# A change to a kernel

A Trainium2 kernel in raw Bass. Each change is traced through the code before it is run; then its result is given, and at the end why.

## The inputs

The reference program's inputs, by name, type and shape:

~~~text
x: float32 [1354, 256]
adj: float32 [1354, 1354]
L0_gnn_Wq: float32 [256, 256]
L0_gnn_bq: float32 [256]
L0_gnn_Wk: float32 [256, 256]
L0_gnn_bk: float32 [256]
L0_gnn_Wv: float32 [256, 256]
L0_gnn_bv: float32 [256]
L1_gnn_W_sa: float32 [256, 256]
L1_gnn_a_sa: float32 [1, 512]
L1_gnn_W_gcnb: float32 [256, 256]
L1_gnn_b_gcnb: float32 [256]
L1_gnn_Wa: float32 [1, 512]
L1_gnn_ba: float32 [1]
L1_gnn_Wb: float32 [1, 512]
L1_gnn_bb: float32 [1]
L2_gnn_W: float32 [256, 256]
L2_gnn_b: float32 [256]
L3_gnn_W: float32 [256, 256]
L3_gnn_U: float32 [256, 256]
~~~

## The kernel

This version passes the check below. Parts that the changes do not touch are left out, as marked.

~~~python
from contextlib import ExitStack
import concourse.bass as bass
from concourse import mybir
ALU = mybir.AluOpType
ACT = mybir.ActivationFunctionType
F32 = mybir.dt.float32
F32R = mybir.dt.float32r
AX_X = mybir.AxisListType.X
P = 128
N = 1354
D = 256
C = D // P
NB = -(-N // P)
NP = NB * P
LAST = N - (NB - 1) * P
W = D + 2
WA = D + 4
BANK = 512
SCORE_CHUNKS = [(0, 452), (452, 452), (904, N - 904)]
PAIRS = (NB + 1) // 2
XB = 3
PER_BANK = 4
P_CHUNKS = [(b * BANK, min((b + 1) * BANK, N)) for b in range(XB)]
# ... lines 24 to 29 stand in the diff
def graph_layers_kernel(nc, x, adj, adjT, wq, wk, wvT, wsa, wgcn, w2, w3, w3T, u3T, asa, cols, rows, eye, out):
    with ExitStack() as ctx:
        def sb(name, shape, dt=F32):
            return ctx.enter_context(nc.sbuf_tensor(name, shape, dt))
        def ps(name, shape):
            return ctx.enter_context(nc.psum_tensor(name, shape, F32))
        def sem(name):
            return ctx.enter_context(nc.semaphore(name))
        def f(ap):
            return ap.bitcast(F32)
        def tiles(ap):
            return ap.rearrange("p (t m) -> p t m", m=P)
        x_sb = sb("x_sb", [P, NB, D])
# ... lines 43 to 65 left out
        bq_rep = sb("bq_rep", [P, C, P])
# ... lines 67 to 72 left out
        pt_lo = sb("pt_lo", [P, NP], F32R)
        at_hi = sb("at_hi", [P, NP], F32R)
        at_lo = sb("at_lo", [P, NP], F32R)
# ... lines 76 to 81 stand in the diff
        mv = sb("mv", [P, 2])
        veps = sb("veps", [P, 1])
        mhalf = sb("mhalf", [P, 1])
        negmean = sb("negmean", [P, 1])
        mr_all = sb("mr_all", [P, NB, 2])
# ... lines 87 to 92 stand in the diff
        mr = sb("mr", [P, 1])
        nb = sb("nb", [P, 1])
        rowsum3 = sb("rowsum3", [P, 2, XB])
# ... lines 96 to 101 left out
        ral = sb("ral", [P, 3])
# ... lines 103 to 107 left out
        slb = a_buf[0]
        s_pair = [s_buf, a_buf[1]]
# ... lines 110 to 119 left out
        t1_buf = vb_buf[:, 0, :]
        wq_sb, wk_sb, w3T_sb, u3T_sb, gq, uw = [
            adjT_sb[:, n // 2, (n % 2) * C * D:(n % 2 + 1) * C * D].rearrange("p (c n) -> p c n", c=C)
            for n in range(6)]
        bv_row, b2_row, bg_row, bab = rows_sb[:, 0:D], rows_sb[:, D:2 * D], rows_sb[:, 2 * D:3 * D], rows_sb[:, 3 * D:]
        bq_col, bk_col = cols_sb[:, 0, :], cols_sb[:, 1, :]
        ps_s = ps("ps_s", [P, 3, BANK])
        ps_x = ps("ps_x", [P, XB, BANK])
        ps_o = ps("ps_o", [P, BANK])
# ... lines 129 to 131 left out
        ps_xb = [ps_t[:, :], ps_s[:, 1, :]]
        ps_left = [ps_s[:, 2, :], ps_x[:, 2, :]]
        x_in = [sem(f"x_in{part}") for part in range(len(X_PARTS))]
        w_in, v_in, lw_in, adjT_in = (sem(n) for n in ("w_in", "v_in", "lw_in", "adjT_in"))
        w2_in, w3_in = sem("w2_in"), sem("w3_in")
        adj_in = [sem("adj_in0"), sem("adj_in1")]
        out_sent = sem("out_sent")
        passed = sem("passed")
        consts_set, pads_set, ident_in = sem("consts_set"), sem("pads_set"), sem("ident_in")
        prep_mm, prep_cp, prep_v = sem("prep_mm"), sem("prep_cp"), sem("prep_v")
        cols_in, wv_in, uw_set, gram_set = sem("cols_in"), sem("wv_in"), sem("uw_set"), sem("gram_set")
        w_hi_set, w_lo_set = sem("w_hi_set"), sem("w_lo_set")
        stats_done, mv_done, veps_set, ln_done = sem("stats_done"), sem("mv_done"), sem("veps_set"), sem("ln_done")
        z_done, zt_done, hhi_done, hlo_done = sem("z_done"), sem("zt_done"), sem("hhi_done"), sem("hlo_done")
        proj_done, biased = sem("proj_done"), sem("biased")
        vhi_done, vlo_done = sem("vhi_done"), sem("vlo_done")
        t_done, thi_done, tlo_done = sem("t_done"), sem("thi_done"), sem("tlo_done")
        scored, added, maxed, shifted, nb_done = (sem("scored"), sem("added"), sem("maxed"), sem("shifted"),
                                                  sem("nb_done"))
        exp_done, p_done, p_end_done, pt_done = sem("exp_done"), sem("p_done"), sem("p_end_done"), sem("pt_done")
        phi_done, plo_done, agg_done = sem("phi_done"), sem("plo_done"), sem("agg_done")
# ... lines 153 to 159 stand in the diff
        nonzero_done, deg_mm = sem("nonzero_done"), sem("deg_mm")
        phi1_done, plo1_done, ahi_done, alo_done = sem("phi1_done"), sem("plo1_done"), sem("ahi_done"), sem("alo_done")
        xa_done, xb_done, t1_done = sem("xa_done"), sem("xb_done"), sem("t1_done")
        zz_done, t2_done, ez_done = sem("zz_done"), sem("t2_done"), sem("ez_done")
        al_set, ral_done, sal_done, z1_done, th_done, half_done, counted = (
            sem(n) for n in ("al_set", "ral_done", "sal_done", "z1_done", "th_done", "half_done", "counted"))
        x1_added, deg_done, mask2_done, agg2_done, x2_added = (sem("x1_added"), sem("deg_done"), sem("mask2_done"),
                                                               sem("agg2_done"), sem("x2_added"))
        from_one = [agg_done, proj_done, x1_added, agg2_done, ln_done, mv_done, th_done, vlo_done, x_added, hlo_done,
                    t1_done, t2_done, zz_done, hi_used, hi1_used, ahi_used,
                    plo_done, rinv_done]
        def start_counts(eng, *sems):
            for s in sems:
                eng.sem_inc(s, 1)
        def wait(eng, s, value):
            if not (isinstance(value, int) and value <= 0):
                eng.wait_ge(s, value + 1 if any(s is t for t in from_one) else value)
        def wait_apart(eng, s, value):
# ... lines 178 to 189 stand in the diff
            return eng.matmul(out_ap, lhs[1], rhs[0], start=False, stop=last, skip_group_check=skip)
        block = ctx.enter_context(nc.Block())
        @block.sync
        def _(sp):
            def weight(dst, src, signal):
                sp.dma_start(dst, src.rearrange("(c p) n -> p c n", p=P)).then_inc(signal, 16)
            def x_part(part):
                b0, b1 = X_PARTS[part]
                sp.dma_start(x_sb[:, b0:b1, :],
                             x[b0 * P:b1 * P, :].rearrange("(b p) d -> p b d", p=P)).then_inc(x_in[part], 16)
            sp.dma_start(cols_sb[:, :, :], cols).then_inc(cols_in, 16)
            x_part(0)
            weight(wq_sb[:, :, :], wq, w_in)
# ... lines 203 to 205 left out
            sp.dma_start(ident[:, :], eye).then_inc(ident_in, 16)
            x_part(2)
            sp.wait_ge(pads_set, 1)
            sp.dma_start(x_sb[0:LAST, NB - 1, :], x[(NB - 1) * P:N, :]).then_inc(x_in[-1], 16)
            weight(w3T_sb[:, :, :], w3T, lw_in)
            weight(u3T_sb[:, :, :], u3T, lw_in)
            sp.dma_start(rows_sb[:, :], rows.partition_broadcast(P)).then_inc(v_in, 16)
            sp.dma_start(asa_sb[:, :, :], asa.partition_broadcast(P)).then_inc(v_in, 16)
            def adj_rows(i, u, half, a):
                base = 6 * a if u == 0 else 5 * a
                if a == 0:
                    if not isinstance(i, int) or i >= 2:
                        wait_apart(sp, added, 3 * i - 3)
                        wait_apart(sp, nonzero_done, i - 1)
                elif not isinstance(i, int) or i >= 2:
                    wait(sp, p_done, (XB - 1) * (i - 1))
                    wait_apart(sp, p_end_done, i - 1)
                sp.dma_start(a_buf[u][:, 0:N], adj[bass.ds(i * P, P), :]).then_inc(adj_in[u], 16)
            def adj_last(a):
                if a == 0:
                    wait(sp, added, 3 * (NB - 2))
                    wait(sp, nonzero_done, NB - 2)
                else:
                    wait(sp, p_done, (XB - 1) * (NB - 2))
                    wait(sp, p_end_done, NB - 2)
                sp.dma_start(a_buf[0][0:LAST, 0:N], adj[(NB - 1) * P:N, :]).then_inc(adj_in[0], 16)
# ... lines 232 to 234 left out
            weight(wg_sb[:, :, 0:D], wgcn, v_in)
            with sp.Fori(1, (NB - 1) // 2, 1) as k:
# ... lines 237 to 243 stand in the diff
            sp.dma_start(w2_sb, w2.rearrange("(c p) n -> p c n", p=P)).then_inc(w2_in, 16)
            sp.wait_ge(w_lo_set, 5)
            sp.dma_start(w3_sb, w3.rearrange("(c p) n -> p c n", p=P)).then_inc(w3_in, 16)
            sp.wait_ge(exp1_done, NB)
            adj_rows(0, 0, 0, 1)
            adj_rows(1, 1, 0, 1)
            with sp.Fori(1, (NB - 1) // 2, 1) as k:
# ... lines 251 to 253 left out
            def send(i):
                wait(sp, x_added, NB + i + 1)
                sp.dma_start(out[bass.ds(i * P, P), :], x_sb[:, i, :]).then_inc(out_sent, 16)
            with sp.Fori(0, NB - 1, 1) as i:
                send(i)
            wait(sp, x_added, 2 * NB)
            sp.dma_start(out[(NB - 1) * P:N, :], x_sb[0:LAST, NB - 1, :]).then_inc(out_sent, 16)
            sp.wait_ge(out_sent, 16 * NB)
        @block.gpsimd
        def _(pool):
            pool.memset(x_sb[64:P, NB - 1, :], 0.0).then_inc(pads_set, 1)
# ... lines 265 to 289 left out
            def count(i, rows):
                wait(pool, counted, i + 1)
                wait(pool, nonzero_done, i + 1)
                pool.tensor_tensor(cnt[0:rows, 0:N], f(cnt[0:rows, 0:N]), f(m_tmp[0:rows, 0:N]),
                                   ALU.add).then_inc(counted, 1)
            pool.memset(f(cnt[:, :]), 0.0).then_inc(counted, 1)
            count(0, P)
            wait(pool, z_done, NB)
            pool.wait_ge(v_in, 64)
            pool.tensor_tensor(x_sb[:, :, :], x_sb[:, :, :], bv_row.unsqueeze(1).broadcast_to((P, NB, D)),
                               ALU.add).then_inc(bv_added, 1)
            with pool.Fori(0, NB - 2, 1) as i:
                count(i + 1, P)
                ln(i, NB)
            count(NB - 1, LAST)
# ... lines 305 to 320 stand in the diff
                pool.tensor_tensor(at_lo[:, :], adjT_sb[:, i, :], f(at_hi[:, :]), ALU.subtract).then_inc(alo_done, 1)
            def add_half(i):
# ... lines 323 to 337 stand in the diff
                    ln(i - 1, 2 * NB)
                add_half(i)
            step1(0, 0)
            with pool.Fori(0, (NB - 5) // 2, 1) as k:
# ... lines 342 to 346 left out
            with pool.Fori(0, NB, 1) as i:
                ln(i, 3 * NB)
            def plus_eye(i, u, half_i):
                wait(pool, adj_in[u], 16 * (half_i + 1 + (6 if u == 0 else 5)))
                pool.tensor_tensor(a_buf[u][:, bass.ds(i * P, P)], a_buf[u][:, bass.ds(i * P, P)], ident[:, :],
                                   ALU.add).then_inc(eye_added, 1)
            def times_s(i, u):
                for b, (at, end) in enumerate(P_CHUNKS[:-1]):
                    wait(pool, exp_done, XB * (NB + i) + b + 1)
# ... lines 356 to 365 left out
            pool.tensor_tensor(a_buf[0][:, (NB - 1) * P:N], a_buf[0][:, (NB - 1) * P:N], ident[:, 0:LAST],
                               ALU.add).then_inc(eye_added, 1)
# ... lines 368 to 370 left out
        def _(act):
            start_counts(act, th_done, t1_done)
            def split_w(dst, src):
                act.activation(dst, src, ACT.Copy).then_inc(w_hi_set, 1)
            def h_hi_part(i, layer):
                wait(act, zt_done, layer * NB + i + 1)
                if layer in (1, 2) and i >= 3:
                    wait(act, proj_done, layer * NB + i - 2)
                act.activation(h_block(i, layer)[0], ps_x[:, i % 2, 0:D].rearrange("p (c n) -> p c n", c=C),
                               ACT.Relu).then_inc(hhi_done, 1)
            def z(i, layer):
                wait(act, ln_done, layer * NB + i + 1)
                if i >= 2:
# ... lines 384 to 392 stand in the diff
                    wait(act, biased, i + 1)
                    act.activation(v_hi[:, i, 0:D], vb_buf[:, u, :], ACT.Copy).then_inc(vhi_done, 1)
                else:
                    wait(act, proj_done, layer * NB + i + 1)
                    if layer == 1:
# ... lines 398 to 408 stand in the diff
                    if i + 2 < NB:
                        h_hi_part(i + 2, layer)
                    if i >= 1:
                        values(i - 1, layer)
                    if i + 4 < NB:
                        z(i + 4, layer)
            def t_hi_part(pair, n, a):
                wait(act, t_done, a * PAIRS + pair + 1)
                for c in range(C):
                    src = ps_t[:, c * D:c * D + n]
                    if a == 0:
                        ins = act.activation(t_hi[:, c, 0:n], src, ACT.Identity, bias=bqk[:, c:c + 1])
                    else:
                        ins = act.activation(t_hi[:, c, 0:n], src, ACT.Copy)
                ins.then_inc(thi_done, 1)
            def exp(i, u, a):
                wait(act, nb_done, a * NB + i + 1)
                wait(act, pt_done, XB * (a * NB + i))
                for b, (at, end) in enumerate(P_CHUNKS):
                    act.activation(p_buf[:, at:end], s_buf[:, at:end], ACT.Exp, bias=nb[:, 0:1],
                                   scale=1.0 if a else 2.0, accum_out=rowsum3[:, u, b:b + 1]).then_inc(exp_done, 1)
            def p_hi_part(i, a):
                for b in range(XB):
                    n = min(PER_BANK, NB - PER_BANK * b) * P
                    wait(act, pt_done, XB * (a * NB + i) + b + 1)
                    if b == 0:
                        wait(act, hi_used, a * NB + i)
                        wait(act, plo_done, XB * (a * NB + i))
                    act.activation(pt_hi[:, b * BANK:b * BANK + n], ps_x[:, b, 0:n], ACT.Copy).then_inc(phi_done, 1)
            def attention(a, after_first=None, before_last=None):
                exp(0, 0, a)
                if after_first:
                    after_first()
                with act.Fori(0, (NB - 3) // 2, 1) as k:
                    i = 2 * k
                    p_hi_part(i, a)
                    exp(i + 1, 1, a)
                    t_hi_part(k + 1, 2 * P, a)
                    p_hi_part(i + 1, a)
                    exp(i + 2, 0, a)
                p_hi_part(NB - 3, a)
# ... lines 450 to 468 stand in the diff
                wait(act, proj_done, NB)
                act.wait_ge(t_done, PAIRS)
# ... lines 471 to 479 stand in the diff
            def adj_hi(i):
# ... lines 481 to 489 stand in the diff
                wait(act, plo1_done, i)
                act.activation(pt_hi[:, :], s_pair[u][:, :], ACT.Exp, scale=-1.0 / TINY).then_inc(phi1_done, 1)
                act.activation(p_buf[:, :], s_pair[u][:, :], ACT.Exp, scale=-1.0 / TINY).then_inc(exp1_done, 1)
            def gate_exp(i):
                wait(act, zz_done, 2 * i + 2)
                wait(act, al_set, 2 * i)
                act.activation(ez[:, :], zzb[:, :], ACT.Exp, scale=-1.0).then_inc(ez_done, 1)
            def t1(i, u):
                wait(act, sal_done, i + 1)
                wait(act, z1_done, i)
                act.activation(t1_buf[:, :], ps_xa[u][:, 0:D], ACT.Copy, scale=sal[:, 0:1]).then_inc(t1_done, 1)
# ... lines 501 to 511 stand in the diff
                if inside or i + 1 < NB:
                    exp1(i + 1, 1 - u)
                t1(i, u)
                if inside or i + 2 < NB:
                    adj_hi(i + 2)
                tanh(i, u)
            step1(0, 0)
            with act.Fori(0, (NB - 3) // 2, 1) as k:
                step1(2 * k + 1, 1)
                step1(2 * k + 2, 0)
            step1(NB - 2, 1)
# ... lines 523 to 537 stand in the diff
        def _(dve):
            def split_w(dst, src, hi, n):
                dve.wait_ge(w_hi_set, n)
                dve.tensor_tensor(dst, src, f(hi), ALU.subtract).then_inc(w_lo_set, 1)
            def ln_stats(i, base):
                wait_apart(dve, mv_done, base + i)
                dve.bn_stats(stats[:, :], x_sb[:, i, :]).then_inc(stats_done, 1)
# ... lines 545 to 552 left out
            def bias(i):
                u = i % 2
                wait(dve, proj_done, 2 * NB + i + 1)
                wait(dve, vlo_done, 3 * NB + i - 1)
                dve.tensor_tensor(vb_buf[:, u, :], v_bank(i, 2)[:, 0:D], b2_row, ALU.add).then_inc(biased, 1)
            def v_lo_part(i, layer):
                u, bank = i % 2, v_bank(i, layer)
                if layer == 1:
                    wait(dve, vhi_done, NB + 2 * i + 1)
                    dve.tensor_tensor(g[1][:, i, :], ps_pair[u][:, 0:W], f(g[0][:, i, :]), ALU.subtract).then_inc(
                        vlo_done, 1)
                    wait(dve, vhi_done, NB + 2 * i + 2)
                    dve.tensor_scalar(right_all[:, bass.ds(i, 1)], bank[:, D:D + 1], TINY, None, ALU.mult)
                    dve.tensor_tensor(ext_all[:, i, :], bank[:, D + 1:D + 3], bab, ALU.add)
                    dve.tensor_tensor(v_lo[:, i, 0:D], bank[:, 0:D], f(v_hi[:, i, 0:D]),
                                      ALU.subtract).then_inc(vlo_done, 1)
                elif layer in (0, 3):
                    wait(dve, vhi_done, (4 * NB if layer else 0) + i + 1)
                    if layer == 0:
                        dve.tensor_scalar(r_all[:, i:i + 1], bank[:, D:D + 1], bqc[:, 0:1], None, ALU.add)
                    dve.tensor_tensor(v_lo[:, i, 0:D], bank[:, 0:D], f(v_hi[:, i, 0:D]),
                                      ALU.subtract).then_inc(vlo_done, 1)
                else:
# ... lines 576 to 584 stand in the diff
                    if i >= 1 and layer == 2:
                        bias(i - 1)
                    if i >= 1:
                        v_lo_part(i - 1, layer)
                    if i + 2 < NB:
                        h_lo_part(i + 2, layer)
            def t_lo_part(pair, n, a):
                wait(dve, thi_done, a * PAIRS + pair + 1)
                for c in range(C):
                    src = ps_t[:, c * D:c * D + n]
                    if a == 0:
                        ins = dve.scalar_tensor_tensor(out=t_lo[:, c, 0:n], in0=src, scalar=bqk[:, c:c + 1],
                                                       in1=f(t_hi[:, c, 0:n]), op0=ALU.add, op1=ALU.subtract)
                    else:
                        ins = dve.tensor_tensor(t_lo[:, c, 0:n], src, f(t_hi[:, c, 0:n]), ALU.subtract)
                ins.then_inc(tlo_done, 1)
# ... lines 601 to 659 left out
            def attention(a, after_first=None, before_last=None):
                mask_rows(0, 0, 0, a)
                add_adj(0, 0, 0, a)
                mask_rows(1, 1, 0, a)
                times_s(0, 0, a)
                if after_first:
                    after_first()
                if a == 0:
                    dve.wait_ge(bv_added, 1)
                with dve.Fori(0, (NB - 3) // 2, 1) as k:
                    i = 2 * k
                    p_lo_part(i, a)
                    add_adj(i + 1, 1, k, a)
                    mask_rows(i + 2, 0, k + 1, a)
                    t_lo_part(k + 1, 2 * P, a)
                    times_s(i + 1, 1, a)
                    add_out(i, 0, a)
                    p_lo_part(i + 1, a)
                    add_adj(i + 2, 0, k + 1, a)
                    mask_rows(i + 3, 1, k + 1, a)
                    times_s(i + 2, 0, a)
                    add_out(i + 1, 1, a)
                p_lo_part(NB - 3, a)
                add_adj(NB - 2, 1, (NB - 2) // 2, a)
                mask_rows(NB - 1, 0, (NB - 1) // 2, a)
                t_lo_part(PAIRS - 1, P, a)
                times_s(NB - 2, 1, a)
                add_out(NB - 3, 0, a)
                p_lo_part(NB - 2, a)
                add_adj(NB - 1, 0, (NB - 1) // 2, a)
                times_s(NB - 1, 0, a)
                add_out(NB - 2, 1, a)
                p_lo_part(NB - 1, a)
                if before_last:
                    before_last()
                add_out(NB - 1, 0, a)
            dve.memset(f(v_hi[:, :, D:D + 1]), 1.0)
            dve.memset(f(v_hi[:, :, D + 1:W]), 0.0)
            dve.memset(f(v_lo[:, :, D:W]), 0.0)
# ... lines 699 to 704 stand in the diff
            dve.tensor_copy(wg_sb[:, :, D:D + 1], cols_sb[:, 2, :].unsqueeze(2))
            dve.tensor_copy(wg_sb[:, :, D + 1:W], cols_sb[:, 4, :].unsqueeze(2))
            dve.tensor_copy(wsa_sb[:, :, D + 1:D + 2], cols_sb[:, 3, :].unsqueeze(2))
            dve.tensor_copy(wsa_sb[:, :, D + 2:D + 3], cols_sb[:, 5, :].unsqueeze(2))
            dve.memset(wsa_sb[:, :, D + 3:WA], 0.0).then_inc(prep_v, 1)
            start_counts(dve, rinv_done, plo_done, mv_done, vlo_done, x_added, hlo_done, t2_done, zz_done)
            def x_part_stats(part):
# ... lines 712 to 715 left out
                for i in range(b0, b1):
                    dve.bn_stats(x_stats[:, i, :], x_sb[:, i, :]).then_inc(stats_done, 1)
                for i in range(b0, b1):
                    dve.wait_ge(stats_done, i + 1)
                    dve.bn_aggr(mr_all[:, i, :], x_stats[:, i, :]).then_inc(mv_done, 1)
            x_part_stats(0)
# ... lines 722 to 734 stand in the diff
                            T_STEP + 1: lambda: t_lo_part(0, 2 * P, 0)})
            def weights1():
                dve.wait_ge(v_in, 64)
                for c in range(C):
                    for s in range(2):
                        dve.wait_ge(prep_v, 1 + 2 * c + s)
                        dve.tensor_tensor_reduce(vb_buf[:, s, :], wsa_sb[:, c, 0:D],
                                                 asa_sb[:, s, :], 1.0, 0.0, ALU.mult, ALU.add,
                                                 wlr[:, c, s:s + 1]).then_inc(prep_v, 1)
                dve.wait_ge(prep_v, 5)
# ... lines 745 to 750 stand in the diff
                split_w(wl_lo[:, :, :], wl_sb[:, :, :], wl_hi[:, :, :], 5)
            attention(0, weights1, ahead1)
            project_all(1)
            def masked(i, u):
                wait(dve, sums_done, i + 1)
                dve.scalar_tensor_tensor(out=s_pair[u][:, :], in0=adjT_sb[:, i, :], scalar=0.0, in1=s_pair[u][:, :],
                                         op0=ALU.is_equal, op1=ALU.add).then_inc(masked_done, 1)
            def leaky(i, u):
                wait(dve, masked_done, i + 1)
                dve.scalar_tensor_tensor(out=s_pair[u][:, :], in0=s_pair[u][:, :], scalar=0.01, in1=s_pair[u][:, :],
# ... lines 761 to 765 left out
            def gates_in(i, u):
                wait(dve, xb_done, i + 1)
# ... lines 768 to 774 stand in the diff
                wait(dve, xa_done, i + 1)
                wait(dve, ez_done, i + 1)
                wait(dve, ral_done, i)
                dve.tensor_scalar(al[:, 0:2], ez[:, :], 1.0, None, ALU.add).then_inc(al_set, 1)
                dve.tensor_scalar(al[:, 2:3], ps_xa[u][:, D:D + 1], EPS, None, ALU.add).then_inc(al_set, 1)
                wait(dve, al_set, 2 * i + 2)
                wait(dve, z1_done, i)
                dve.reciprocal(ral[:, :], al[:, :]).then_inc(ral_done, 1)
                wait(dve, ral_done, i + 1)
                wait(dve, t1_done, i)
                dve.tensor_tensor(sal[:, :], ral[:, 0:1], ral[:, 2:3], ALU.mult).then_inc(sal_done, 1)
# ... lines 786 to 792 stand in the diff
                ln_stats(i, 2 * NB)
            dve.wait_ge(adjT_in, 16)
# ... lines 795 to 812 left out
            with dve.Fori(0, (NB - 3) // 2, 1) as k:
                step1(2 * k + 1, 1)
# ... lines 815 to 820 stand in the diff
            dve.tensor_copy(deg[:, 0:NB - 1], ps_x[:, 2, 0:NB - 1])
            dve.tensor_copy(deg[0:LAST, NB - 1:NB], ps_x[0:LAST, 2, NB - 1:NB]).then_inc(deg_done, 1)
            dve.wait_ge(deg_done, 1)
            dve.reciprocal(rdeg[:, :], deg[:, :]).then_inc(deg_done, 1)
            project_all(2)
# ... lines 826 to 829 left out
            def out2(i, u):
                wait(dve, agg2_done, i + 1)
                dve.scalar_tensor_tensor(out=x_sb[:, i, :], in0=ps_pair[u][:, 0:D], scalar=rdeg[:, bass.ds(i, 1)],
                                         in1=x_sb[:, i, :], op0=ALU.mult, op1=ALU.add).then_inc(x2_added, 1)
# ... lines 834 to 838 left out
            with dve.Fori(0, (NB - 1) // 2, 1) as k:
                for u in range(2):
                    mask2(2 * k + u + 1, 1 - u)
# ... lines 842 to 847 stand in the diff
        @block.tensor
        def _(pe):
            start_counts(pe, agg_done, proj_done, agg2_done, hi_used, hi1_used, ahi_used)
            def weight_product(out_ap, lhsT, rhs):
                for m in range(C):
                    for c in range(C):
# ... lines 854 to 872 stand in the diff
                    wait(pe, hlo_done, layer * NB + i - 1)
                u = i % 2
# ... lines 875 to 880 stand in the diff
                if layer == 1 and i >= 2:
                    wait(pe, vlo_done, NB + 2 * (i - 1))
                elif layer != 1 and i >= 3:
                    wait(pe, vlo_done, {0: 0, 2: 3 * NB, 3: 4 * NB}[layer] + i - 2)
                hi, lo = h_block(i, layer)
                for c in range(C):
# ... lines 887 to 890 left out
                    if layer == 0:
                        ins = products(pe, bank[:, 0:W], h, wb, a, b)
                    elif layer == 1:
                        products(pe, bank[:, 0:WA], h, wa, a, b)
                        products(pe, ps_pair[u][:, 0:W], h, wb, a, b)
                        ins = products(pe, ps_left[u][:, 0:P], (wl_hi[:, c, :], wl_lo[:, c, :]), h, a, b)
                    elif layer == 2:
                        ins = products(pe, bank[:, 0:D], h, [w[:, 0:D] for w in wa], a, b)
                    else:
# ... lines 900 to 907 stand in the diff
                        transpose_z(i + 2, layer)
                    project(i, layer)
                    if i in others:
                        others[i]()
            def make_t(pair, at, n, a):
                wait(pe, tlo_done, a * PAIRS + pair)
                for m in range(C):
                    for c in range(C):
                        ins = products(pe, ps_t[:, m * D:m * D + n],
                                       (wa_hi[:, c, m * P:(m + 1) * P], wa_lo[:, c, m * P:(m + 1) * P]),
                                       (hT[0][:, c, bass.ds(at, n)], hT[1][:, c, bass.ds(at, n)]), c == 0, c == C - 1)
                ins.then_inc(t_done, 1)
            def score(i, u, pair, a):
                wait(pe, tlo_done, a * PAIRS + pair + 1)
                mine = slice(u * P, (u + 1) * P)
                for n, (at, size) in enumerate(SCORE_CHUNKS):
                    wait(pe, added, 3 * (a * NB + i - 1) + n + 1)
                    for c in range(C):
                        ins = products(pe, ps_s[:, n, 0:size], (t_hi[:, c, mine], t_lo[:, c, mine]),
                                       (hT[0][:, c, at:at + size], hT[1][:, c, at:at + size]), c == 0, c == C - 1)
                    ins.then_inc(scored, 1)
            def transpose_p(i, a):
                for b in range(XB):
                    if a == 0:
                        wait(pe, exp_done, XB * i + b + 1)
                    elif b < XB - 1:
                        wait(pe, p_done, (XB - 1) * i + b + 1)
                    else:
                        wait(pe, p_end_done, i + 1)
                    wait(pe, plo_done, XB * (a * NB + i - 1) + b + 1)
                    n = min(PER_BANK, NB - PER_BANK * b)
                    for t in range(n):
                        j = PER_BANK * b + t
                        ins = pe.transpose(ps_x[:, b, t * P:(t + 1) * P], p_buf[:, j * P:(j + 1) * P], ident[:, :])
                    ins.then_inc(pt_done, 1)
            def weighted(out_ap, p, v, wait_lo, hi_sem):
                for j in range(NB):
                    at = slice(j * P, (j + 1) * P)
                    pe.matmul(out_ap, p[0][:, at], v[0](j), start=(j == 0), stop=False)
                    ins = pe.matmul(out_ap, p[0][:, at], v[1](j), start=False, stop=False)
                ins.then_inc(hi_sem, 1)
                wait_lo()
# ... lines 950 to 961 stand in the diff
                    after_first()
                transpose_p(0, a)
                if a == 0:
                    pe.wait_ge(gram_set, 1)
                with pe.Fori(0, (NB - 3) // 2, 1) as k:
                    i = 2 * k
                    score(i + 1, 1, k, a)
                    make_t(k + 1, 2 * P * (k + 1), 2 * P, a)
                    aggregate(i, a)
                    transpose_p(i + 1, a)
                    score(i + 2, 0, k + 1, a)
                    aggregate(i + 1, a)
                    transpose_p(i + 2, a)
                score(NB - 2, 1, PAIRS - 2, a)
                make_t(PAIRS - 1, (NB - 1) * P, P, a)
                aggregate(NB - 3, a)
                transpose_p(NB - 2, a)
# ... lines 979 to 985 stand in the diff
            project_all(0, 1, {T_STEP: lambda: first_t(0)})
            pe.wait_ge(lw_in, 32)
            pe.wait_ge(prep_cp, 4)
            weight_product(ps_o, u3T_sb, w3T_sb)
# ... lines 990 to 996 stand in the diff
                wait(pe, ahi_done, i + 1)
                if later:
                    wait(pe, t2_done, i - 1)
                    wait(pe, zz_done, 2 * i - 2)
                weighted(ps_xb[u][:, 0:W], (at_hi, at_lo), (lambda j: g[0][:, j, :], lambda j: g[1][:, j, :]),
# ... lines 1002 to 1007 left out
            wait(pe, vlo_done, 3 * NB)
            aggregate1(0, 0)
            pe.wait_ge(counted, NB + 1)
            for j in range(NB):
                w = min(P, N - j * P)
                ins = pe.matmul(ps_x[0:w, 2, j:j + 1], f(cnt[:, j * P:j * P + w]), ones[:, :], start=True, stop=True)
            ins.then_inc(deg_mm, 1)
            aggregate1(1, 1)
# ... lines 1016 to 1025 stand in the diff
                        ins = pe.matmul(ps_pair[u][:, 0:D], m_buf[u][:, j * P:(j + 1) * P], part[:, j, 0:D],
# ... lines 1027 to 1033 stand in the diff
def kernel(**inputs):
    import numpy as _np
    import concourse.bacc as _bacc
# ... lines 1037 to 1063 left out
~~~

## The check

Each version is built for the chip and then run in the instruction-level simulator with its race detector on. The run must end, and the outputs must be finite and agree with the reference within bounds. A version can fail by a data race, a semaphore race, a deadlock, NaN or inf, wrong values, a read of memory that it has not written, or a refusal by the build. The simulator fills memory that was never written with NaN and refuses most reads of bytes that still belong to an earlier tile.

## Change 1, to the kernel above

~~~diff
--- before.py
+++ after.py
@@ -24,6 +24,7 @@
 X_PARTS = [(0, 3), (3, 7), (7, NB - 1)]
 EPS = 1e-5
 BIG = 3.0e38
+EARLY = NB - 3
 T_STEP = NB - 2
 TINY = 2.0 ** -60
 HALF_SCALE = 0.5 * D ** -0.5
@@ -76,6 +77,7 @@
         h_hi = sb("h_hi", [P, 3, C, P], F32R)
         h_lo = sb("h_lo", [P, 3, C, P], F32R)
         z_buf = sb("z_buf", [P, 2, D])
+        t2_buf = sb("t2_buf", [P, 2, D])
         th_buf = sb("th_buf", [P, D])
         vb_buf = sb("vb_buf", [P, 2, D])
         stats = sb("stats", [P, 6])
@@ -87,6 +89,7 @@
         right_all = sb("right_all", [P, NB])
         ext_all = sb("ext_all", [P, NB, 2])
         ones = sb("ones", [P, 1])
+        halves = sb("halves", [P, 1])
         r_all = sb("r_all", [P, NB])
         mx3 = sb("mx3", [P, 4])
         mx = sb("mx", [P, 1])
@@ -153,7 +156,7 @@
         hi_used, hi1_used, ahi_used = sem("hi_used"), sem("hi1_used"), sem("ahi_used")
         rinv_done, x_added = sem("rinv_done"), sem("x_added")
         rstd_set = sem("rstd_set")
-        bv_added, half_added, summed = sem("bv_added"), sem("half_added"), sem("summed")
+        bv_added, summed = sem("bv_added"), sem("summed")
         eye_added, mask3_done = sem("eye_added"), sem("mask3_done")
         sums_done, masked_done, leaky_done, exp1_done = (sem("sums_done"), sem("masked_done"), sem("leaky_done"),
                                                          sem("exp1_done"))
@@ -178,12 +181,6 @@
             wait(eng, s, value)
             if not isinstance(value, int):
                 eng.sem_inc(passed, 1)
-        def pairs(eng, count, step):
-            with eng.Fori(0, count // 2, 1) as k:
-                for u in range(2):
-                    step(2 * k + u, u, k)
-            if count % 2:
-                step(count - 1, 0, count // 2)
         def products(eng, out_ap, lhs, rhs, first, last, skip=False):
             eng.matmul(out_ap, lhs[0], rhs[0], start=first, stop=False, skip_group_check=skip)
             eng.matmul(out_ap, lhs[0], rhs[1], start=False, stop=False, skip_group_check=skip)
@@ -237,7 +234,7 @@
                 for u in range(2):
                     adj_rows(2 * k + u, u, k, 0)
             adj_last(0)
-            sp.wait_ge(prep_mm, 4)
+            sp.wait_ge(prep_mm, 5)
             sp.wait_ge(w_lo_set, 2)
             sp.dma_start(adjT_sb[:, :, :], adjT.rearrange("b p n -> p b n")).then_inc(adjT_in, 16)
             sp.wait_ge(w_lo_set, 2)
@@ -305,16 +302,12 @@
             pool.wait_ge(counted, NB + 1)
             for i in range(NB - 2, NB):
                 ln(i, NB)
-            wait(pool, z_done, 2 * NB)
-            pool.tensor_scalar(x_sb[:, :, :], x_sb[:, :, :], 0.5, None, ALU.add).then_inc(half_added, 1)
-            pool.wait_ge(half_added, 1)
-            def sums(i, u):
+            def sums(i, u, j0=0, j1=NB):
                 if not isinstance(i, int) or i >= 2:
                     wait(pool, exp1_done, i - 1)
-                pool.tensor_tensor(tiles(s_pair[u][:, :]),
-                                   slb[:, bass.ds(i * P, P)].unsqueeze(1).broadcast_to((P, NB, P)),
-                                   right_all[:, :].unsqueeze(2).broadcast_to((P, NB, P)),
-                                   ALU.add).then_inc(sums_done, 1)
+                return pool.tensor_tensor(tiles(s_pair[u][:, :])[:, j0:j1, :],
+                                          slb[:, bass.ds(i * P, P)].unsqueeze(1).broadcast_to((P, j1 - j0, P)),
+                                          right_all[:, j0:j1].unsqueeze(2).broadcast_to((P, j1 - j0, P)), ALU.add)
             def adj_lo(i):
                 wait(pool, xb_done, i)
                 wait(pool, ahi_done, i + 1)
@@ -323,15 +316,17 @@
                 wait(pool, half_done, i + 1)
                 pool.tensor_tensor(x_sb[:, i, :], x_sb[:, i, :], th_buf[:, :], ALU.add).then_inc(x1_added, 1)
             adj_lo(0)
+            wait(pool, vlo_done, NB + 2 * EARLY)
+            sums(0, 0, 0, EARLY)
             wait(pool, vlo_done, 3 * NB)
-            sums(0, 0)
-            sums(1, 1)
+            sums(0, 0, EARLY, NB).then_inc(sums_done, 1)
+            sums(1, 1).then_inc(sums_done, 1)
             adj_lo(1)
-            sums(2, 0)
+            sums(2, 0).then_inc(sums_done, 1)
             def step1(i, u):
                 inside = not isinstance(i, int)
                 if inside or i + 3 < NB:
-                    sums(i + 3, 1 - u)
+                    sums(i + 3, 1 - u).then_inc(sums_done, 1)
                 if inside or i + 2 < NB:
                     adj_lo(i + 2)
                 if inside or i >= 1:
@@ -384,9 +379,6 @@
                     wait(act, zt_done, layer * NB + i - 1)
                 act.activation(z_buf[:, i % 2, :], x_sb[:, i, :], ACT.Identity, bias=mr_all[:, i, 0:1],
                                scale=mr_all[:, i, 1:2]).then_inc(z_done, 1)
-            def project_ahead(layer):
-                z(0, layer)
-                z(1, layer)
             def values(i, layer):
                 u, bank = i % 2, v_bank(i, layer)
                 if layer == 2:
@@ -398,11 +390,12 @@
                         act.activation(slb[:, i * P:(i + 1) * P], ps_left[u][:, 0:P], ACT.Copy, scale=TINY)
                         act.activation(g[0][:, i, :], ps_pair[u][:, 0:W], ACT.Copy).then_inc(vhi_done, 1)
                     act.activation(v_hi[:, i, 0:D], bank[:, 0:D], ACT.Copy).then_inc(vhi_done, 1)
-            def project_all(layer, others={}):
+            def first_h(layer):
                 h_hi_part(0, layer)
                 z(2, layer)
                 h_hi_part(1, layer)
                 z(3, layer)
+            def project_all(layer, others={}):
                 for i in range(NB + 1):
                     if i in others:
                         others[i]()
@@ -450,19 +443,24 @@
                 exp(NB - 2, 1, a)
                 t_hi_part(PAIRS - 1, P, a)
                 p_hi_part(NB - 2, a)
-                exp(NB - 1, 0, a)
                 if before_last:
                     before_last()
+                exp(NB - 1, 0, a)
                 p_hi_part(NB - 1, a)
-            project_ahead(0)
-            act.wait_ge(prep_cp, 3)
+            z(0, 0)
+            z(1, 0)
+            h_hi_part(0, 0)
+            z(2, 0)
+            h_hi_part(1, 0)
+            act.wait_ge(prep_cp, 1)
             act.wait_ge(wv_in, 16)
             split_w(wb_hi[:, :, :], wv_sb[:, :, :])
+            z(3, 0)
             def split_gq():
                 act.wait_ge(prep_cp, 4)
                 split_w(wa_hi[:, :, 0:D], gq)
             project_all(0, {2: split_gq, T_STEP + 1: lambda: t_hi_part(0, 2 * P, 0)})
-            act.wait_ge(prep_mm, 3)
+            act.wait_ge(prep_mm, 4)
             act.activation(uw, ps_o[:, :].rearrange("p (c n) -> p c n", c=C), ACT.Copy).then_inc(uw_set, 1)
             def weights1():
                 act.wait_ge(prep_v, 6)
@@ -471,9 +469,10 @@
                 split_w(wa_hi[:, :, :], wsa_sb[:, :, :])
                 split_w(wb_hi[:, :, :], wg_sb[:, :, :])
                 split_w(wl_hi[:, :, :], wl_sb[:, :, :])
-                project_ahead(1)
+                z(0, 1)
+                z(1, 1)
             def set_gram():
-                act.wait_ge(prep_mm, 4)
+                act.wait_ge(prep_mm, 5)
                 act.activation(gram[:, :, :], ps_o[:, :].rearrange("p (c n) -> p c n", c=C),
                                ACT.Copy).then_inc(gram_set, 1)
             attention(0, set_gram, weights1)
@@ -481,9 +480,11 @@
                 wait(act, ahi_used, i)
                 wait(act, alo_done, i)
                 act.activation(at_hi[:, :], adjT_sb[:, i, :], ACT.Copy).then_inc(ahi_done, 1)
-            act.wait_ge(adjT_in, 16)
-            adj_hi(0)
-            project_all(1)
+            def first_adj():
+                act.wait_ge(adjT_in, 16)
+                adj_hi(0)
+            first_h(1)
+            project_all(1, {2: first_adj})
             def exp1(i, u):
                 wait(act, leaky_done, i + 1)
                 wait(act, hi1_used, i)
@@ -501,11 +502,12 @@
             def tanh(i, u):
                 wait(act, z1_done, i + 1)
                 wait(act, x1_added, i)
-                act.activation(th_buf[:, :], z_buf[:, u, :], ACT.Tanh, scale=0.5).then_inc(th_done, 1)
+                act.activation(th_buf[:, :], t2_buf[:, u, :], ACT.Tanh, scale=0.5).then_inc(th_done, 1)
                 wait(act, th_done, i + 1)
-                act.activation(th_buf[:, :], th_buf[:, :], ACT.Copy, scale=0.5).then_inc(half_done, 1)
+                act.activation(th_buf[:, :], th_buf[:, :], ACT.Identity, bias=halves[:, 0:1],
+                               scale=0.5).then_inc(half_done, 1)
+            adj_hi(1)
             exp1(0, 0)
-            adj_hi(1)
             def step1(i, u):
                 inside = not isinstance(i, int)
                 gate_exp(i)
@@ -523,15 +525,19 @@
             act.wait_ge(w2_in, 16)
             wait(act, proj_done, 2 * NB)
             split_w(wa_hi[:, :, 0:D], w2_sb[:, :, :])
+            z(0, 2)
+            z(1, 2)
+            first_h(2)
             step1(NB - 1, 0)
-            project_ahead(2)
             project_all(2)
             wait(act, proj_done, 3 * NB)
             act.wait_ge(gram_set, 1)
             act.wait_ge(w3_in, 16)
             split_w(wa_hi[:, :, 0:D], gram[:, :, :])
             split_w(wb_hi[:, :, 0:D], w3_sb[:, :, :])
-            project_ahead(3)
+            z(0, 3)
+            z(1, 3)
+            first_h(3)
             project_all(3, {T_STEP + 1: lambda: t_hi_part(0, 2 * P, 1)})
             attention(1)
         @block.vector
@@ -576,9 +582,10 @@
                     wait(dve, vhi_done, 3 * NB + i + 1)
                     dve.tensor_tensor(v_lo[:, i, 0:D], vb_buf[:, u, :], f(v_hi[:, i, 0:D]),
                                       ALU.subtract).then_inc(vlo_done, 1)
-            def project_all(layer, others={}):
+            def first_h(layer):
                 h_lo_part(0, layer)
                 h_lo_part(1, layer)
+            def project_all(layer, others={}):
                 for i in range(NB + 1):
                     if i in others:
                         others[i]()
@@ -699,6 +706,7 @@
             dve.memset(wv_sb[:, :, D + 1:W], 0.0)
             dve.memset(deg[:, :], 1.0)
             dve.memset(ones[:, :], 1.0)
+            dve.memset(halves[:, :], 0.5)
             dve.wait_ge(cols_in, 16)
             for c in range(C):
                 dve.tensor_copy(bq_rep[:, c, :], bq_col[:, c:c + 1].broadcast_to((P, P)))
@@ -722,13 +730,15 @@
             dve.wait_ge(prep_mm, 1)
             dve.tensor_scalar(wv_sb[:, :, D:D + 1], ps_x[:, 2, 0:C].unsqueeze(2), HALF_SCALE, None,
                               ALU.mult).then_inc(prep_cp, 1)
+            first_h(0)
+            dve.wait_ge(prep_mm, 2)
             dve.tensor_scalar(bqk[:, :], ps_x[:, 2, C:2 * C], HALF_SCALE, None, ALU.mult).then_inc(prep_cp, 1)
             dve.tensor_scalar(bqc[:, :], ps_x[:, 2, 2 * C:2 * C + 1], HALF_SCALE, None, ALU.mult).then_inc(prep_cp, 1)
             x_part_stats(1)
             split_w(wb_lo[:, :, :], wv_sb[:, :, :], wb_hi[:, :, :], 1)
             x_part_stats(2)
             def set_gq():
-                dve.wait_ge(prep_mm, 2)
+                dve.wait_ge(prep_mm, 3)
                 dve.tensor_scalar(gq, ps_o[:, :].rearrange("p (c n) -> p c n", c=C), HALF_SCALE, None,
                                   ALU.mult).then_inc(prep_cp, 1)
             project_all(0, {1: set_gq, 4: lambda: split_w(wa_lo[:, :, 0:D], gq, wa_hi[:, :, 0:D], 2),
@@ -745,6 +755,7 @@
                 dve.tensor_copy(wl_sb[:, :, :], wlr[:, :, 0:1].broadcast_to((P, C, P)))
                 dve.tensor_copy(wsa_sb[:, :, D:D + 1], wlr[:, :, 1:2]).then_inc(prep_v, 1)
             def ahead1():
+                first_h(1)
                 dve.wait_ge(prep_v, 6)
                 split_w(wa_lo[:, :, :], wsa_sb[:, :, :], wa_hi[:, :, :], 3)
                 split_w(wb_lo[:, :, :], wg_sb[:, :, :], wb_hi[:, :, :], 4)
@@ -768,7 +779,7 @@
                 wait(dve, th_done, i - 1)
                 wait(dve, ez_done, i)
                 dve.tensor_tensor(zz[:, :], ps_xb[u][:, D:W], ext_all[:, i, :], ALU.add).then_inc(zz_done, 1)
-                dve.tensor_tensor(z_buf[:, u, :], ps_xb[u][:, 0:D], bg_row, ALU.add).then_inc(t2_done, 1)
+                dve.tensor_tensor(t2_buf[:, u, :], ps_xb[u][:, 0:D], bg_row, ALU.add).then_inc(t2_done, 1)
                 wait(dve, zz_done, 2 * i + 1)
                 dve.tensor_scalar(zzb[:, :], zz[:, :], -87.0, None, ALU.max).then_inc(zz_done, 1)
             def gate(i, u):
@@ -786,7 +797,7 @@
             def join(i, u):
                 wait(dve, t1_done, i + 1)
                 wait(dve, t2_done, i + 1)
-                dve.scalar_tensor_tensor(out=z_buf[:, u, :], in0=z_buf[:, u, :], scalar=ral[:, 1:2], in1=t1_buf[:, :],
+                dve.scalar_tensor_tensor(out=t2_buf[:, u, :], in0=t2_buf[:, u, :], scalar=ral[:, 1:2], in1=t1_buf[:, :],
                                          op0=ALU.mult, op1=ALU.add).then_inc(z1_done, 1)
             def stats1(i):
                 wait_apart(dve, x1_added, i + 1)
@@ -815,6 +826,7 @@
                 step1(2 * k + 2, 0)
             step1(NB - 2, 1)
             split_w(wa_lo[:, :, 0:D], w2_sb[:, :, :], wa_hi[:, :, 0:D], 6)
+            first_h(2)
             step1(NB - 1, 0)
             stats1(NB - 1)
             dve.wait_ge(deg_mm, 1)
@@ -842,6 +854,7 @@
                     out2(2 * k + u, u)
             split_w(wa_lo[:, :, 0:D], gram[:, :, :], wa_hi[:, :, 0:D], 7)
             split_w(wb_lo[:, :, 0:D], w3_sb[:, :, :], wb_hi[:, :, 0:D], 8)
+            first_h(3)
             out2(NB - 1, 0)
             project_all(3, {T_STEP + 1: lambda: t_lo_part(0, 2 * P, 1)})
             attention(1)
@@ -854,19 +867,6 @@
                         ins = pe.matmul(out_ap[:, m * D:(m + 1) * D], lhsT[:, c, m * P:(m + 1) * P], rhs[:, c, :],
                                         start=(c == 0), stop=(c == C - 1))
                 ins.then_inc(prep_mm, 1)
-            pe.wait_ge(w_in, 32)
-            pe.wait_ge(prep_v, 1)
-            for m in range(C):
-                for col, (w, b) in ((m, (wq_sb, bk_col)), (C + m, (wk_sb, bq_col))):
-                    for c in range(C):
-                        pe.matmul(ps_x[:, 2, col:col + 1], w[:, c, m * P:(m + 1) * P], b[:, c:c + 1],
-                                  start=(c == 0), stop=(c == C - 1))
-            for c in range(C):
-                ins = pe.matmul(ps_x[:, 2, 2 * C:2 * C + 1], bq_rep[:, c, :], bk_col[:, c:c + 1],
-                                start=(c == 0), stop=(c == C - 1))
-            ins.then_inc(prep_mm, 1)
-            weight_product(ps_o, wq_sb, wk_sb)
-            pe.wait_ge(ident_in, 16)
             def transpose_z(i, layer):
                 wait(pe, z_done, layer * NB + i + 1)
                 if i >= 2:
@@ -875,6 +875,25 @@
                 for c in range(C):
                     ins = pe.transpose(ps_x[:, u, c * P:(c + 1) * P], z_buf[:, u, c * P:(c + 1) * P], ident[:, :])
                 ins.then_inc(zt_done, 1)
+            def weight_column(col, w, b):
+                for m in range(C):
+                    for c in range(C):
+                        ins = pe.matmul(ps_x[:, 2, col + m:col + m + 1], w[:, c, m * P:(m + 1) * P], b[:, c:c + 1],
+                                        start=(c == 0), stop=(c == C - 1))
+                return ins
+            pe.wait_ge(w_in, 32)
+            pe.wait_ge(prep_v, 1)
+            weight_column(0, wq_sb, bk_col).then_inc(prep_mm, 1)
+            pe.wait_ge(ident_in, 16)
+            transpose_z(0, 0)
+            transpose_z(1, 0)
+            pe.wait_ge(prep_cp, 1)
+            weight_column(C, wk_sb, bq_col)
+            for c in range(C):
+                ins = pe.matmul(ps_x[:, 2, 2 * C:2 * C + 1], bq_rep[:, c, :], bk_col[:, c:c + 1],
+                                start=(c == 0), stop=(c == C - 1))
+            ins.then_inc(prep_mm, 1)
+            weight_product(ps_o, wq_sb, wk_sb)
             def project(i, layer):
                 u, bank = i % 2, v_bank(i, layer)
                 wait(pe, hlo_done, layer * NB + i + 1)
@@ -900,8 +919,6 @@
                         ins = products(pe, bank[:, 0:D], h, [w[:, 0:D] for w in wb], a, b)
                 ins.then_inc(proj_done, 1)
             def project_all(layer, weights, others={}):
-                transpose_z(0, layer)
-                transpose_z(1, layer)
                 pe.wait_ge(w_lo_set, weights)
                 for i in range(NB):
                     if i + 2 < NB:
@@ -950,12 +967,16 @@
                 for j in range(NB):
                     ins = pe.matmul(out_ap, p[1][:, j * P:(j + 1) * P], v[0](j), start=False, stop=(j == NB - 1))
                 return ins
-            def aggregate(i, a):
+            def aggregate(i, a, then=None):
                 wait(pe, x_added, a * NB + i)
                 wait(pe, phi_done, XB * (a * NB + i) + XB)
+                def before_lo():
+                    wait(pe, plo_done, XB * (a * NB + i) + XB)
+                    if then:
+                        then()
                 weighted(ps_o[:, 0:D], (pt_hi, pt_lo), (lambda j: v_hi[:, j, 0:D], lambda j: v_lo[:, j, 0:D]),
-                         lambda: wait(pe, plo_done, XB * (a * NB + i) + XB), hi_used).then_inc(agg_done, 1)
-            def attention(a, after_first=None):
+                         before_lo, hi_used).then_inc(agg_done, 1)
+            def attention(a, after_first=None, before_last_lo=None):
                 wait(pe, vlo_done, 5 * NB if a else NB)
                 score(0, 0, 0, a)
                 if after_first:
@@ -979,7 +1000,7 @@
                 score(NB - 1, 0, PAIRS - 1, a)
                 aggregate(NB - 2, a)
                 transpose_p(NB - 1, a)
-                aggregate(NB - 1, a)
+                aggregate(NB - 1, a, before_last_lo)
             def first_t(a):
                 pe.wait_ge(w_lo_set, 8 if a else 2)
                 make_t(0, 0, 2 * P, a)
@@ -990,7 +1011,10 @@
             def layer3_weights():
                 pe.wait_ge(uw_set, 1)
                 weight_product(ps_o, w3T_sb, uw)
-            attention(0, layer3_weights)
+            def first_z(layer):
+                transpose_z(0, layer)
+                transpose_z(1, layer)
+            attention(0, layer3_weights, lambda: first_z(1))
             project_all(1, 5)
             def aggregate1(i, u):
                 later = not isinstance(i, int) or i >= 2
@@ -1016,10 +1040,11 @@
             with pe.Fori(1, (NB - 1) // 2, 1) as k:
                 for u in range(2):
                     aggregate1(2 * k + u, u)
+            first_z(2)
             aggregate1(NB - 1, 0)
             wait(pe, t1_done, NB)
             project_all(2, 6)
-            def aggregate2(i, u, k):
+            def aggregate2(i, u):
                 wait(pe, mask2_done, i + 1)
                 for j in range(NB):
                     for part in (v_hi, v_lo):
@@ -1027,7 +1052,11 @@
                                         start=(j == 0 and part is v_hi), stop=(j == NB - 1 and part is v_lo))
                 ins.then_inc(agg2_done, 1)
             wait(pe, vlo_done, 4 * NB)
-            pairs(pe, NB, aggregate2)
+            with pe.Fori(0, NB // 2, 1) as k:
+                for u in range(2):
+                    aggregate2(2 * k + u, u)
+            first_z(3)
+            aggregate2(NB - 1, 0)
             project_all(3, 8, {T_STEP: lambda: first_t(1)})
             attention(1)
 _INS = ["x", "adj", "adjT", "wq", "wk", "wvT", "wsa", "wgcn", "w2", "w3", "w3T", "u3T", "asa", "cols", "rows", "eye"]
~~~

### Trace

**1. Hunks in order.**
- Constants: EARLY = 8 (NB = 11). New SBUF t2_buf [P,2,D] and halves [P,1].
- half_added and `pairs` are removed.
- SP waits prep_mm 5 before the adjT load.
- Pool: the +0.5 on x_sb goes, with its z_done 2·NB wait. sums(0) is split into tiles 0..7 and 8..10.
- ACT: project_ahead becomes explicit z calls plus first_h. weights1 precedes exp(NB-1). adj_hi(0) sits inside project_all(1). adj_hi(1) precedes exp1(0). tanh reads t2_buf and adds halves.
- DVE: first_h is moved earlier in every layer. The gate sum uses t2_buf.
- PE: weight columns are split, with transposes of layer 0 between them. first_z(1) is inside the last aggregate, first_z(2) before aggregate1(10), first_z(3) before aggregate2(10).

**2. prep_mm numbering.** The increments are now columns 0 and 1 (1), columns 2..4 (2), gq (3), u3T·w3T (4) and w3T·uw (5). The waits are DVE 1, 2 and 3, ACT 4, ACT gram 5 and SP 5. The adjT load overwrites wq, wk, w3T, u3T, gq and uw. Product 5 reads w3T and uw, and w_lo_set 2 covers gq. All match.

**3. Start of layer 0.** Is there a cycle?
- PE: columns 0 and 1, ident_in, transpose_z(0), transpose_z(1), then `wait_ge(prep_cp, 1)`.
- ACT: z0, z1, h_hi(0) (zt_done 1), z2 (zt_done 1, ln_done 3), h_hi(1), then prep_cp 1.
- DVE: x_part_stats(0) covers tiles 0..2, then prep_mm 1, prep_cp 1, first_h(0) (hhi_done 1 and 2), prep_mm 2, x_part_stats(1).

Tile 3 needs the second statistics part, and z(3,0) stands after h_hi(1), so DVE is free to reach it. No cycle appears.

Could DVE read ps_x bank 2 while PE writes it? The Trainium skill's PSUM page calls two engines in one bank × quadrant a collision. PE holds its second batch until prep_cp 1, which is on the DVE reader itself. The transposes use banks 0 and 1. wv_sb column D is ready at prep_cp 1, the count ACT now waits for. bqk is covered by ACT's later prep_cp 4 wait, and bqc by w_lo_set 1, whose split DVE issues after it and which PE awaits before project(0, 0).

**4. End of attention(0).** ACT runs weights1 before exp(10).
- It needs prep_v 6 (DVE's early weights1), proj_done NB and t_done 6. PE issues make_t(5) before aggregate(8), so that does not depend on exp(10).
- z(0,1) and z(1,1) need ln_done 12 and 13, for rows 0 and 1, added long before. z_buf was last read by layer 0 transposes, whose zt_done 11 ACT already awaited in h_hi_part(10,0).

PE aggregate(10): hi products wait phi_done 33. before_lo waits plo_done 33, then transposes overwrite ps_x banks 0 and 1. Both readers of transposed P are therefore finished. ps_o is a different bank, so the open accumulation keeps its bits.

DVE: p_lo_part(10) stands before ahead1, so plo_done 33 does not depend on first_h(1). first_h(1) needs hhi_done 12 and 13. ACT supplies these after p_hi_part(10), from zt_done 12 and 13. The lo splits then reach w_lo_set 5, and PE enters project_all(1). No cycle.

**5. Pool's early sums.** `wait(pool, vlo_done, NB + 2 * EARLY)` is 11 + 16, plus one for from_one. Layer 1 increments vlo_done twice per tile, the second after right_all is written. Count 16 is therefore v_lo of tile 7, and right_all[:,0:8] is complete. slb block 0 was written by ACT before the vhi_done that DVE awaited. ACT writes later slb blocks and DVE later right_all columns, disjoint from the reads. s_buf's last reader, exp(10), precedes all this. s_pair[1] waits for 3·NB as before. The second half carries sums_done, so DVE sees one count per row. Each Q7 core takes its own partitions in sequence, and completion joins all eight cores.

adj_lo(0) blocks Pool until ahi_done 1. ACT gives that at project_all(1) index 2, after adjT_in, which depends on nothing Pool does next.

**6. Removal of the +0.5.** Which ordering goes with z_done 2·NB? The next x_sb write by Pool is add_half(0), behind half_done 1. ACT issues that after every z(i,1) in its strict FIFO; vlo_done 3·NB also implies them. The value is equivalent: 0.5·tanh + 0.5 enters once per row. halves is memset before prep_v, long before the first tanh; a [P,1] SBUF bias is legal.

**7. adj_hi(1) before exp1(0).** It waits ahi_used 1 and alo_done 1. PE's printed aggregate1 begins with ahi_done and the ps_xb product. Its hi half needs no exp1, and adj_lo(0) precedes all Pool sums. The wait can be met.

**8. t2_buf.** gates_in writes slot u after `wait(dve, th_done, i - 1)`, so tanh(i-2) has read that slot. join waits t2_done i+1, tanh waits z1_done i+1. z_buf is now free, so z(0,2) and z(1,2) can run before row 10's gate.

**9. first_z(2).** PE needs z_done 23 and 24, which ACT gives after step1(9). Row 10's exp1 is in ACT step1(9) and adj_hi(10) in step1(8), so aggregate1(10) is not starved. DVE runs first_h(2) after step1(9). A cycle would need DVE step1(9) to ask for xb_done 11. The body of DVE step1 is left out and gives no ground for that. z(3,2) needs ln of row 3 only.

Does it overwrite ps_xa before `t1_done, NB`? ps_xa's definition is left out. Banks named for ps_xb are ps_t and ps_s bank 1, and nothing printed puts ps_xa in ps_x banks 0 or 1.

**10. first_z(3).** Fori covers rows 0..9, then the transposes, then row 10. ps_pair coexists with ps_x bank 0/1 transposes in layer 1's project, so the banks differ. mask2(10) is issued in DVE's last trip, before first_h(3). h_hi_part(0,3) writes hT early; m_buf's placement is left out.

**11. Space.** Growth is 2 KiB and a few bytes; the total cannot be formed from the printed allocations.

**12. Weighing.** The riskiest access is first_z(1) overwriting ps_x during the last aggregate, closed by `wait(pe, plo_done, XB * (a * NB + i) + XB)` together with the phi_done wait. No printed line yields a race or cycle. The residue is in unseen aliases and the DVE step order. The forecast is a pass.

Verdict before the run: it passes the check (chance of passing: 82 in 100).

### Result

The version failed with a data race.

~~~text
PsumBankConflict: PSUM bank conflict (core 0): DVE READ(ps_o) and the earlier PE WRITE(ps_o) both use PSUM bank 6, partitions 0-31, and nothing orders them: the earlier instruction is PE instruction #885 and engine DVE is only synchronized with PE instructions through #868.
Prior Instruction I-3164 :  PE Matmult out=[dt.float32@ps_o_set:[[512, 128], [1, 258]]] in=[dt.float32r@wb_hi_set+258:[[516, 128], [1, 258]], dt.float32r@h_lo_set+128:[[768, 128], [1, 128]]] start_tensor_calc=False stop_tensor_calc=True tile_size=(128, 128) tile_position=(0, 0) 
Current Instruction I-1719 : DVE TensorScalarPtr wait:S[agg_done]>=12 out=[dt.float32@x_sb_set+2560:[[2816, 128], [1, 256]]] in=[dt.float32@ps_o_set:[[512, 128], [1, 256]], dt.float32@rinv_set:[[1, 128], [1, 1]], dt.float32@x_sb_set+2560:[[2816, 128], [1, 256]]] op0=AluOpType.mult reverse0=False op1=AluOpType.add reverse1=False apply_transpose=False is_tensor_scalar_addr=False is_scalar_tensor_tensor=True is_tensor_tensor_scan=False negate_second_output=False  update:S[x_added]++1
~~~

## Trying a fix

The DVE reader, x_sb offset 2560 = 10·256, is `add_out(NB - 1, 0, a)`, waiting for agg_done 12. PE #868 fits the last aggregate's end: two transposes and nine c=0 products reach #879, three bank products #882, three more #885. So #885 ends `project(0, 1)`'s product into `ps_pair[0]`, which is ps_o. Formerly `h_lo_part(0, 1)` ran after attention, so hlo_done also meant that row 10 had been read. `first_h(1)` in `ahead1` now gives it earlier, and w_lo_set 5 also precedes the read. PE needs x_added for all NB rows before projecting; this keeps the early transposes and halves. For layer 2, t1_done NB orders the gate reads; `out2(NB - 1, 0)` reads ps_o, but layers 2 and 3 project likely into ps_s, and `v_bank` is left out.

~~~diff
--- before.py
+++ after.py
@@ -1016,4 +1016,5 @@
                 transpose_z(1, layer)
             attention(0, layer3_weights, lambda: first_z(1))
+            wait(pe, x_added, NB)
             project_all(1, 5)
             def aggregate1(i, u):
~~~

x_added starts at one, so the wait asks for NB + 1, reached by row 10's add_out. That read needs only the last aggregate and `first_h(1)`, whose transposes PE issued inside that aggregate, so no cycle forms. Its next increments come with attention(1), ordered after this wait. The remaining risk is a hidden conflict in layers 2 or 3, where early halves precede the degree copy and out2(10), or in the unprinted ps_xa banks. Chance of passing: 80 in 100.

The patched version passed the check.

The run confirms that waiting for row 10's `add_out` cures the fault; the patched version was not run on a chip. It gives up the overlap of that read with `transpose_z(2, 1)` and `project(0, 1)`, but keeps the early `first_z(1)`, `first_h(1)` and weight splits. That layers 2 and 3 project into `ps_s` was a guess at left-out lines. The run shows no conflict there, and calls for no second mend. The try also said that the read needs only the last aggregate and `first_h(1)`. That is too narrow: `ahead1` stands before the read and also waits for `prep_v` 6 and, in its three splits, for `w_hi_set` 3 to 5. DVE gives `prep_v` 6 itself in its own, earlier `weights1`, and ACT gives the `w_hi_set` counts in its `weights1`, before `exp(NB - 1, 0, a)`, so the new wait still closes no cycle.

## Why change 1 failed

The deciding rule is in the Trainium skill's PSUM page: accesses by two engines to one bank × quadrant must be ordered. Before the change, DVE queue order together with PE's `wait(pe, hlo_done, layer * NB + i + 1)` supplied that order.

A chip could be harmed too (not run). If the projection comes first, its matmul with the start flag overwrites row tile 10's sum, and accesses that overlap in time raise `PSUM_COLLISION`, mostly with wrong reads.

The trace in hindsight. Step 4 failed. It followed `first_h(1)` only for a cycle and closed with "The lo splits then reach w_lo_set 5, and PE enters project_all(1). No cycle." It never asked which later read the old `hlo_done` wait had covered. "ps_o is a different bank" was true for the transposes, but was not tested for the projection that follows them. Step 12 repeated the omission: "No printed line yields a race or cycle" passed over the lost release, which the printed lines do show, although the assignment of `ps_pair` to `ps_o` is left out. The riskiest access was not `first_z(1)` on `ps_x` but the projection on `ps_o`.

Counting banks points to the answer. PSUM has eight: `ps_s` 3, `ps_x` 3, `ps_o` and, though its allocation is left out, likely one for `ps_t`. Layer 1 transposes into `ps_x` 0 and 1, and `ps_left` takes `ps_s` 2 and `ps_x` 2. Two `v_bank` and two `ps_pair` banks would then fill the remaining four, `ps_o` among them. In `attention`, `before_last()` stands directly before `add_out(NB - 1, 0, a)`, which put the moved call ahead of the read.

To carry over. When a producer call moves ahead of another access on the same queue, list every wait on its semaphore and check whether that wait also released the bank or buffer of that access. For PSUM, count the banks to see which ones the next phase overwrites.
